# A change to a kernel

A Trainium2 kernel in raw Bass for eight cores. Each change is traced through the code before it is run; then its result is given, and at the end why.

## The inputs

From the reference program:

~~~python
kernel_name = 'mk_seq_preln_d1_jaxref_1024_3f6bd9'
def setup_inputs(seed: int = 0):
    np.random.seed(seed)
    _w = jnp.asarray
    def _L0_attn_setup():
        import jax, jax.numpy as jnp
        import numpy as np
        import math
        DK = 1024
        key = jax.random.key(seed)
        k1, k2 = jax.random.split(key)
        x = jax.random.normal(k1, (4, 2048, 1024), dtype=jnp.float32)
        W = jax.random.normal(k2, (1024, 3 * DK), dtype=jnp.float32) * (1.0 / math.sqrt(1024))
        b = jnp.zeros((3 * DK,), dtype=jnp.float32)
        return {'x': x, 'W': W, 'b': b}
    _L0_attn_in = _L0_attn_setup()
    def _L0_ffn_setup():
        import jax, jax.numpy as jnp
        import numpy as np
        D = 1024
        F = 1024
        E = 8
        K = 2
        B, T = (2, 2048)
        def _moe_forward(x, router_w, w1, w2, shared_gate_up, shared_down, shared_gate_w):
            b, t, d = x.shape
            xf = x.reshape(-1, d)
            n = xf.shape[0]
            logits = xf @ router_w
            probs = jax.nn.softmax(logits, axis=-1)
            topw, topi = jax.lax.top_k(probs, K)
            combine = jnp.zeros((n, E), dtype=probs.dtype).at[jnp.arange(n)[:, None], topi].add(topw)
            h = jax.nn.silu(jnp.einsum('nd,edf->nef', xf, w1))
            ye = jnp.einsum('nef,efd->ned', h, w2)
            routed = jnp.einsum('ne,ned->nd', combine, ye)
            gu = xf @ shared_gate_up
            gate, up = (gu[:, :F], gu[:, F:])
            shared = jax.nn.silu(gate) * up @ shared_down
            shared = jax.nn.sigmoid(xf @ shared_gate_w) * shared
            return (routed + shared).reshape(b, t, d)
        key = jax.random.key(seed)
        ks = jax.random.split(key, 7)
        std = 0.02
        x = jax.random.normal(ks[0], (B, T, D), dtype=jnp.float32)
        router_w = jax.random.normal(ks[1], (D, E), dtype=jnp.float32) * std
        w1 = jax.random.normal(ks[2], (E, D, F), dtype=jnp.float32) * std
        w2 = jax.random.normal(ks[3], (E, F, D), dtype=jnp.float32) * std
        shared_gate_up = jax.random.normal(ks[4], (D, 2 * F), dtype=jnp.float32) * std
        shared_down = jax.random.normal(ks[5], (F, D), dtype=jnp.float32) * std
        shared_gate_w = jax.random.normal(ks[6], (D, 1), dtype=jnp.float32) * std
        return {'x': x, 'router_w': router_w, 'w1': w1, 'w2': w2, 'shared_gate_up': shared_gate_up, 'shared_down': shared_down, 'shared_gate_w': shared_gate_w}
    _L0_ffn_in = _L0_ffn_setup()
    _d = {
        "L0_attn_x": _L0_attn_in["x"],
        "L0_attn_W": _L0_attn_in["W"],
        "L0_attn_b": _L0_attn_in["b"],
        "L0_ffn_router_w": _L0_ffn_in["router_w"],
        "L0_ffn_w1": _L0_ffn_in["w1"],
        "L0_ffn_w2": _L0_ffn_in["w2"],
        "L0_ffn_shared_gate_up": _L0_ffn_in["shared_gate_up"],
        "L0_ffn_shared_down": _L0_ffn_in["shared_down"],
        "L0_ffn_shared_gate_w": _L0_ffn_in["shared_gate_w"],
    }
    _x0 = _d["L0_attn_x"]
    _d["L0_attn_x"] = jax.random.normal(jax.random.fold_in(jax.random.key(seed), 1), (2, 8192, 1024), dtype=_x0.dtype)
    del _x0
    return _d
~~~

## The kernel

This version passes the check below. Parts that the changes do not touch are left out, as marked.

~~~python
import numpy as np
import concourse.bass as bass
import concourse.mybir as mybir
from concourse.bass_utils import run_bass_kernel_spmd
F32 = mybir.dt.float32
BF16 = mybir.dt.bfloat16
U32 = mybir.dt.uint32
I32 = mybir.dt.int32
AF = mybir.ActivationFunctionType
ALU = mybir.AluOpType
AX = mybir.AxisListType
D = 1024
NT = 16
NKB = 8
SEQ = 8192
NEG_BIG = -9.0e15
EPS = 1e-5
CAP = 640
class Engine:
    def __init__(self, nc, name, other=None):
        self.sem = other.sem if other else nc.alloc_semaphore("s_" + name)
        self.n = 0
        self.q = []
        self.passed = {}
    def branch(self, nc, name, other=None):
        b = Engine(nc, name, other)
        b.passed = dict(self.passed)
        return b
    def wait(self, *tokens):
        for t in tokens:
            if t is None:
                continue
            sem, val = t
            if val <= 0 or self.passed.get(id(sem), 0) >= val:
                continue
            self.passed[id(sem)] = val
            self.q.append(lambda e, s=sem, v=val: e.wait_ge(s, v))
    def do(self, fn, *tokens):
        self.wait(*tokens)
        self.n += 1
        self.q.append(lambda e, f=fn, s=self.sem: f(e).then_inc(s, 1))
        return (self.sem, self.n)
    def quiet(self, fn, *tokens):
        self.wait(*tokens)
        self.q.append(fn)
    def dma(self, fn, slot, *tokens):
        self.wait(*tokens)
        slot.n += 16
        self.q.append(lambda e, f=fn, s=slot.sem: f(e).then_inc(s, 16))
        return (slot.sem, slot.n)
def in_pieces(queue, slot, n, out, src, *tokens):
    w, v = out.shape[-1] // n, src.shape[-1] // n
    for i in range(n):
        k = queue.dma(lambda e, i=i: e.dma_start(out=out[:, i * w:(i + 1) * w], in_=src[:, i * v:(i + 1) * v]), slot,
                      *tokens)
    return k
class Slot:
    def __init__(self, nc, name, other=None):
        self.sem = other.sem if other else nc.alloc_semaphore("d_" + name)
        self.n = 0
def build_program():
    nc = bass.Bass("TRN2", target_bir_lowering=False)
    def dram(name, shape, dty=F32, kind="ExternalInput"):
        return nc.dram_tensor(name, shape, dty, kind=kind).ap()
    xkv = dram("xkv", [SEQ, D])
    wqt = dram("wqt", [8, 128, 1024])
    wkt = dram("wkt", [8, 128, 1024])
    wvh = dram("wvh", [128, 8192])
    idenh = dram("idenh", [128, 128], BF16)
    bqk = dram("bqk", [128, 16])
# ... lines 71 to 79 left out
    G = dram("G", [7 * CAP + 2048, D], BF16, kind="Internal")
    R = dram("R", [6 * 128, D], kind="Internal")
    Y = dram("Y", [8 * CAP, D], kind="Internal")
    out = dram("out", [NT * 128, D], kind="ExternalOutput")
    base = (nc.sbuf_base + 63) // 64 * 64
    def at(name, cols, dty, off):
        return nc.alloc_sbuf_tensor_at(name, [128, cols], dty, offset=base + off)
    O = [at(f"O{t}", 1024, F32, 4096 * t) for t in range(NT)]
    QT = at("QT", 8 * 2048, BF16, 65536)
    XT = [at("XT0", 8192, BF16, 98304), at("XT1", 8192, BF16, 131072)]
    XN = [at("XN0", 8192, BF16, 114688), at("XN1", 8192, BF16, 147456)]
    M = at("M", 8192, BF16, 163840)
    WV = at("WV", 8192, BF16, 163840)
    xr = at("xr", 1024, F32, 188416)
    NP, NPT = 3, 2
    P = [at(f"P{i}", 1024, BF16, 192512 + 2048 * i) for i in range(NP)]
    xf = [at(f"xf{i}", 1024, BF16, 198656 + 2048 * i) for i in range(2)]
    PT = [at(f"PT{i}", 1024, BF16, 202752 + 2048 * i) for i in range(NPT)]
    zero = at("zero", 1024, BF16, 188416)
    mask = at("mask", 512, BF16, 206848)
    bvr = at("bvr", 512, BF16, 207872)
# ... lines 101 to 108 left out
    def small(name, cols, dty=F32):
        nbytes = (cols * (2 if dty == BF16 else 4) + 31) // 32 * 32
        t = at(name, cols, dty, small_at[0])
        small_at[0] += nbytes
        return t
    WQT = at("WQT", 8192, BF16, 0)
    WKT = at("WKT", 8192, BF16, 16384)
# ... lines 116 to 162 left out
    psum = lambda name: nc.alloc_psum_tensor(name, [128, 1024], F32)
# ... lines 164 to 169 left out
    SP = Engine(nc, "sp")
    POOL = Engine(nc, "pool")
    DVE = Engine(nc, "dve")
    ACT = Engine(nc, "act")
    PE = Engine(nc, "pe")
    def slots(name, k):
        return [Slot(nc, f"{name}{i}") for i in range(k)]
# ... lines 177 to 180 left out
    d_stage = {key: Slot(nc, "st_%s%d" % key) for key in stage}
    d_first = {key: Slot(nc, "fi_%s%d" % key) for key in stage if key[0] == "x" or key[0] == "O" and key[1] > 7}
    d_xr = slots("xr", 1)[0]
    d_turn = [slots("turn0", 8), slots("turn1", 8)]
    d_own = slots("own", 14)
    d_pt = slots("pt", NPT)
    d_sc = slots("sc", 2)
    d_zero = slots("zero", 1)[0]
    d_r, d_rb = slots("r", 6), slots("rb", 6)
    d_wv = slots("wv", 1)[0]
    d_at = slots("at", 2)
    d_xf = slots("xf", 2)
# ... lines 193 to 200 left out
    def ln_job(slot, row, key, xn, xt, xn_free=(), xt_free=(), load_after=()):
        return dict(slot=slot, row=row, key=key, xn=xn, xt=xt, xn_free=xn_free, xt_free=xt_free, load_after=load_after)
    def ln_load(jb, queue):
        buf = stage[jb["key"]]
        row = jb["row"]
        jb["in"] = in_pieces(queue, (d_first if queue is SP else d_stage)[jb["key"]], 2, buf, xkv[row:row + 128, :],
                             stage_free.get(jb["key"]), *jb["load_after"])
        stage_free[jb["key"]] = "loading"
    def ln_stats(jb):
        buf = stage[jb["key"]]
        z = ln_n[0] % 4
        ln_n[0] += 1
        jb["z"] = z
        DVE.do(lambda e: e.bn_stats(out=st[z][:, 0:6], in_=buf[:, 0:512]), jb["in"], rs_free[z])
        a = DVE.do(lambda e: e.bn_stats(out=st[z][:, 6:12], in_=buf[:, 512:1024]))
        jb["mv"] = DVE.do(lambda e: e.bn_aggr(out=mv[z], in_=st[z][:]), a)
    def rstd(z, a):
        b = ACT.do(lambda e: e.activation(out=rs[z][:, 0:1], in_=mv[z][:, 1:2], func=AF.Ln, bias=eps), a, k_eps)
        return ACT.do(lambda e: e.activation(out=rs[z][:, 1:2], in_=rs[z][:, 0:1], func=AF.Exp, scale=-0.5), b)
    def minus_mean(z, b):
        return DVE.do(lambda e: e.tensor_scalar(out=nb[z], in0=mv[z][:, 0:1], scalar1=rs[z][:, 1:2], scalar2=-1.0,
                                                op0=ALU.mult, op1=ALU.mult), b)
    def ln_norm(jb, on_dve):
# ... lines 224 to 236 left out
        if "next" in jb:
            ln_load(jb["next"], POOL)
    def ln_turn(jb):
        dst, src = jb["xt"], jb["xn"]
        jb["turned"] = SP.dma(lambda e: e.dma_start_transpose(dst, src), jb["slot"], jb["normed"],
                              *[f() for f in jb["xt_free"]])
    def ln_steps(jobs):
        out_ = []
        for i in range(len(jobs) + 2):
            if i < len(jobs):
                out_.append(lambda i=i: ln_stats(jobs[i]))
            if 0 <= i - 1 < len(jobs):
                out_.append(lambda i=i: ln_norm(jobs[i - 1], False))
            if 0 <= i - 2 < len(jobs):
                out_.append(lambda i=i: ln_turn(jobs[i - 2]))
        return out_
    block_done = {}
    proj_done = {}
    kv = {}
    own = {}
    xn_at = lambda z, j: XN[z][:, j * 1024:(j + 1) * 1024]
    xt_at = lambda z, j: XT[z][:].rearrange("p (h d n) -> p h d n", h=2, d=8)[:, j // 4, :,
                                                                             (j % 4) * 128:(j % 4) * 128 + 128]
    xo_at = lambda t: XT[1][:, (t // 2 % 4) * 2048:(t // 2 % 4) * 2048 + 2048].rearrange(
        "p (d n) -> p d n", d=8)[:, :, (t % 2) * 128:(t % 2) * 128 + 128]
    for j in range(8):
        kv[0, j] = ln_job(d_turn[0][j], j * 128, ("O", 8 + j), xn_at(0, j), xt_at(0, j))
    own_keys = [("x", 0), ("x", 1)] + [("O", t) for t in range(8, 12)] * 3
    for t in range(2, 16):
        own[t] = ln_job(d_own[t - 2], (t // 2) * 1024 + (t % 2) * 512, own_keys[t - 2], xn_at(1, (t - 2) % 8), xo_at(t),
                        [lambda t=t: own[t - 8]["turned"]] if t >= 10 else [],
                        [lambda t=t: proj_done[t // 2 - 4]] if t // 2 > 4 else [],
                        [(d_wk[7].sem, 16)] if t < 8 else [])
    keys1 = [("x", 0), ("x", 1), ("O", 15), ("O", 14), ("x", 0), ("x", 1), ("x", 0), ("x", 1)]
    for j in range(8):
        kv[1, j] = ln_job(d_turn[1][j], 1024 + j * 128, keys1[j], xn_at(1, j), xt_at(1, j),
                          [lambda j=j: own[j + 10 if j < 6 else j + 2]["turned"]], [lambda: proj_done[7]])
    for kb in range(2, NKB):
        z = kb % 2
        gone = lambda kb=kb: block_done[kb - 2]
        keys = [("x", 0), ("x", 1), ("Y%d" % z, 0), ("Y%d" % z, 1), ("x", 0), ("x", 1), ("x", 0), ("x", 1)]
        if kb >= 5:
            keys = [("x", 0), ("x", 1)] + [("O", t) for t in range(6)]
        for j in range(8):
            more = [lambda kb=kb, i=i: kv[kb, i]["normed"] for i in (2, 3)] if j >= 4 and kb < 5 else []
            kv[kb, j] = ln_job(d_turn[z][j], kb * 1024 + j * 128, keys[j], xn_at(z, j), xt_at(z, j), [gone], [gone] + more)
    for chain in ([kv[1, 0], kv[1, 4], kv[1, 6]], [kv[1, 1], kv[1, 5], kv[1, 7]],
                  *[[kv[0, j], own[j + 4], own[j + 8], own[j + 12]] for j in range(4)]):
        for p, q in zip(chain, chain[1:]):
            p["next"] = q
    for kb in range(1, 5):
        for i in range(2):
            kv[kb, 6 + i]["next"] = kv[kb + 1, i]
    for kb in range(2, 5):
        for i in range(2):
            kv[kb, i]["next"] = kv[kb, 4 + i]
            kv[kb, 4 + i]["next"] = kv[kb, 6 + i]
    for kb in range(5, NKB - 1):
        for j in range(8):
            kv[kb, j]["next"] = kv[kb + 1, j]
    k_bqk = SP.dma(lambda e: e.dma_start(out=bqk_sb[:], in_=bqk), d_const[0])
    z0 = DVE.do(lambda e: e.memset(bvs[:], 0.0))
    k_bv = None
    for i in range(4):
        h = i % 2
        k_bv = SP.dma(lambda e, i=i, h=h: e.dma_start(out=bvs[32 * i:32 * i + 1, :], in_=bvh[:, h * 512:h * 512 + 512]),
                      d_const[4 + i], z0)
    for j in range(4):
        ln_load(kv[0, j], SP)
    k_eps = DVE.do(lambda e: e.memset(eps, EPS))
    k_ones = DVE.do(lambda e: e.memset(ones[:], 1.0))
    for c in range(8):
        POOL.dma(lambda e, c=c: e.dma_start(out=WQT[:, c * 1024:(c + 1) * 1024], in_=wqt[c]), d_wq[c])
        POOL.dma(lambda e, c=c: e.dma_start(out=WKT[:, c * 1024:c * 1024 + 512], in_=wkt[c][:, 0:512]), d_wq[c])
    for c in range(8):
        POOL.dma(lambda e, c=c: e.dma_start(out=WKT[:, c * 1024 + 512:c * 1024 + 1024], in_=wkt[c][:, 512:1024]),
                 d_wk[c])
    k_rw = POOL.dma(lambda e: e.dma_start(out=rwg[:], in_=rwgh), d_const[3])
    for h in range(2):
        k_sel = DVE.do(lambda e, h=h: e.memset(sel[h][:], 0.0))
    for i in range(4):
        k_sel = DVE.do(lambda e, i=i: e.memset(sel[i % 2][32 * i:32 * i + 1, :], 1.0), k_sel)
    DVE.do(lambda e: e.tensor_copy(bqk_bf[:], bqk_sb[:]), k_bqk)
    a = DVE.do(lambda e: e.tensor_tensor(out=bb[:], in0=bqk_sb[:, 0:8], in1=bqk_sb[:, 8:16], op=ALU.mult))
    k_bb = DVE.do(lambda e: e.tensor_copy(bb_bf[:], bb[:]), a)
    k_zero = DVE.do(lambda e: e.memset(zero[:], 0.0))
    first = ln_steps([kv[0, j] for j in range(4)])
    for s in first:
        s()
    for j in range(4, 8):
        ln_load(kv[0, j], SP)
    ln_load(own[2], SP)
    ln_load(own[3], SP)
    k_mask = SP.dma(lambda e: e.dma_start(out=mask[:], in_=maskh), d_const[1])
    k_iota = SP.dma(lambda e: e.dma_start(out=iota8[:], in_=iotah), d_const[2])
    k_tri = SP.dma(lambda e: e.dma_start(out=tri[:], in_=trih), d_tri)
    def evict_m(h, b, tok):
        dst = M[:, b * 1024 + h * 512:b * 1024 + h * 512 + 512]
        if b % 2:
            return ACT.do(lambda e: e.activation(out=dst, in_=bank[b], func=AF.Identity, scale=1.0 / 32.0), tok)
        return DVE.do(lambda e: e.tensor_scalar(out=dst, in0=bank[b], scalar1=1.0 / 32.0, scalar2=None,
                                                op0=ALU.mult), tok)
    def mm_m(h, b, c):
        return lambda e: e.matmul(bank[b], WQT[:, c * 1024 + b * 128:c * 1024 + b * 128 + 128],
                                  WKT[:, c * 1024 + h * 512:c * 1024 + h * 512 + 512], start=(c == 0), stop=(c == 7))
    tok = [None] * 8
    for c in range(8):
        PE.wait((d_wq[c].sem, 32))
        for b in range(8):
            if c == 7:
                tok[b] = PE.do(mm_m(0, b, c))
            else:
                PE.quiet(mm_m(0, b, c))
    m_free = [evict_m(0, b, tok[b]) for b in range(8)]
    more = ln_steps([kv[0, j] for j in range(4, 8)] + [own[2], own[3]])
    for b in range(8):
        PE.wait(m_free[b])
        for c in range(8):
            PE.wait((d_wk[c].sem, 16))
            if c == 7:
                tok[b] = PE.do(mm_m(1, b, c))
            else:
                PE.quiet(mm_m(1, b, c))
        m_free[b] = evict_m(1, b, tok[b])
        for s in more[b * 2:b * 2 + 2]:
            s()
    for s in more[16:]:
        s()
    a = DVE.do(lambda e: e.tensor_copy(bvr[:], bvs[:]), *[(d_const[4 + i].sem, 16) for i in range(4)])
    k_bvr = DVE.do(lambda e: e.tensor_tensor(out=bvr[64:128, :], in0=bvs[64:128, :], in1=bvr[64:128, :],
                                             op=ALU.subtract), a)
    k_e640 = DVE.do(lambda e: e.tensor_scalar(out=e640[:], in0=iota8[:], scalar1=float(CAP), scalar2=None,
                                              op0=ALU.mult), k_iota)
    k_taken = [DVE.do(lambda e: e.tensor_copy(taken[:], e640[:]), k_e640)]
    k_Mv, k_Ma = m_free[6], m_free[7]
    PE.wait(m_free[0], m_free[1], m_free[2], k_bb, k_ones)
    for o, W_, s0 in ((0, WKT, 0), (1, WQT, 8)):
        for d in range(8):
            for c in range(8):
                fn = lambda e, d=d, c=c, o=o, W_=W_, s0=s0: e.matmul(
                    bank[o][:, d:d + 1], W_[:, c * 1024 + d * 128:c * 1024 + d * 128 + 128],
                    bqk_bf[:, s0 + c:s0 + c + 1], start=(c == 0), stop=(c == 7))
                if d == 7 and c == 7:
                    k_uw = PE.do(fn)
                else:
                    PE.quiet(fn)
    for c in range(8):
        fn = lambda e, c=c: e.matmul(bank[2][:, 0:1], ones[:], bb_bf[:, c:c + 1], start=(c == 0), stop=(c == 7))
        if c == 7:
            k_b0 = PE.do(fn)
        else:
# ... lines 388 to 402 left out
    def project(p):
        if p == 0:
            jobs = [kv[0, 0], kv[0, 4]]
            x4 = XT[0][:].rearrange("p (h d n) -> p h d n", h=2, d=8)
            rhs = lambda d: x4[:, :, d, 0:128]
            lhs = lambda d, a: x4[:, a, d, 0:128]
        else:
            jobs = [own[2 * p], own[2 * p + 1]]
            at0 = (p % 4) * 2048
            rhs = lambda d: XT[1][:, at0 + d * 256:at0 + d * 256 + 256]
            lhs = lambda d, a: XT[1][:, at0 + d * 256 + a * 128:at0 + d * 256 + a * 128 + 128]
        PE.wait(k_Mv, k_Ma, jobs[0]["turned"], jobs[1]["turned"])
        toks = []
        for d2 in range(8):
            i = ring_n[0] % 3
            ring_n[0] += 1
            PE.wait(ring_free[i])
            for d1 in range(8):
                fn = lambda e, d1=d1, d2=d2, i=i: e.matmul(
                    ring[i][:, 0:256], M[:, d1 * 1024 + d2 * 128:d1 * 1024 + d2 * 128 + 128], rhs(d1),
                    start=(d1 == 0), stop=(d1 == 7))
                if d1 == 7:
                    k = PE.do(fn)
                else:
                    PE.quiet(fn)
            dst = QT[:, d2 * 2048 + p * 256:d2 * 2048 + p * 256 + 256]
            if d2 % 2:
                ring_free[i] = ACT.do(lambda e, i=i, dst=dst, d2=d2: e.activation(
                    out=dst, in_=ring[i][:, 0:256], func=AF.Identity, bias=u_sb[:, d2:d2 + 1]), k, k_u)
            else:
                ring_free[i] = DVE.do(lambda e, i=i, dst=dst, d2=d2: e.tensor_scalar(
                    out=dst, in0=ring[i][:, 0:256], scalar1=u_sb[:, d2:d2 + 1], scalar2=None, op0=ALU.add), k, k_u)
            toks.append(ring_free[i])
        qt_ready[2 * p] = qt_ready[2 * p + 1] = toks
        PE.wait(misc_free[0], k_w)
        for a in range(2):
            for d in range(8):
                fn = lambda e, a=a, d=d: e.matmul(misc[:, a:a + 1], lhs(d, a), w_bf[:, d:d + 1],
                                                  start=(d == 0), stop=(d == 7))
                if a == 1 and d == 7:
                    k = PE.do(fn)
                else:
                    PE.quiet(fn)
        proj_done[p] = k
        misc_free[0] = sq_ready[2 * p] = sq_ready[2 * p + 1] = DVE.do(lambda e: e.tensor_scalar(
            out=s_q[:, 2 * p:2 * p + 2], in0=misc[:, 0:2], scalar1=b0, scalar2=None, op0=ALU.add), k, k_b0)
# ... lines 449 to 452 left out
    def halves(x):
        kb, t = units[x]
        return 1 if t == 2 * kb else 2
    p_free = [None, None, k_bvr]
    p_n = [0]
    def p_next():
        i = p_n[0] % NP
        p_n[0] += 1
        return i
    qk_tok, exp_tok, corr_tok, pt_tok, av_tok, o_tok, nm_tok = {}, {}, {}, {}, {}, {}, {}
    qk_last = {}
    def qk(x):
        kb, t = units[x]
        j = x % 2
        PE.wait(sp_free[j], sp_wait0[0] if x == 0 else None)
        PE.wait(*qt_ready[t])
        for h in range(halves(x)):
            PE.wait(*[kv[kb, h * 4 + i]["turned"] for i in range(4)])
            for d in range(8):
                fn = lambda e, d=d, h=h: e.matmul(
                    sp[j][:, h * 512:h * 512 + 512], QT[:, d * 2048 + t * 128:d * 2048 + t * 128 + 128],
                    XT[kb % 2][:, h * 4096 + d * 512:h * 4096 + d * 512 + 512], start=(d == 0), stop=(d == 7))
                if d == 7:
                    qk_tok[x] = PE.do(fn)
                else:
                    PE.quiet(fn)
        qk_last[t] = qk_tok[x]
    def softmax(x):
        kb, t = units[x]
        j, z = x % 2, x % 4
        n = 512 * halves(x)
        a = qk_tok[x]
        if t // 2 == kb:
            m = n - 512
            a = DVE.do(lambda e: e.tensor_tensor(out=sp[j][:, m:m + 512], in0=sp[j][:, m:m + 512], in1=mask[:],
                                                 op=ALU.add), a, k_mask)
        a = DVE.do(lambda e: e.reduce_max(lb[:, z:z + 1], sp[j][:, 0:n], axis=AX.X, negate=True), a)
        new = nm[:, 2 * t + kb % 2:2 * t + kb % 2 + 1]
        old = nm[:, 2 * t + (kb + 1) % 2:2 * t + (kb + 1) % 2 + 1]
        if kb == 0:
            a = DVE.do(lambda e: e.tensor_tensor(out=new, in0=lb[:, z:z + 1], in1=s_q[:, t:t + 1],
                                                 op=ALU.subtract), a, sq_ready[t])
        else:
            a = DVE.do(lambda e: e.scalar_tensor_tensor(out=new, in0=lb[:, z:z + 1], scalar=s_q[:, t:t + 1], in1=old,
                                                        op0=ALU.subtract, op1=ALU.min), a, nm_tok[t], corr_of.get(t))
        nm_tok[t] = a
        a = ACT.do(lambda e: e.activation(out=ebias[:, z:z + 1], in_=new, func=AF.Identity, bias=s_q[:, t:t + 1]), a)
        p = p_next()
        exp_tok[x] = ACT.do(lambda e: e.activation(out=P[p][:, 0:n], in_=sp[j][:, 0:n], func=AF.Exp,
                                                   bias=ebias[:, z:z + 1], accum_out=lsum[:, z:z + 1]),
                            a, p_free[p], o_tok.get(x - 4))
        sp_free[j] = exp_tok[x]
        if kb > 0:
            corr_tok[x] = ACT.do(lambda e: e.activation(out=corr[:, z:z + 1], in_=old, func=AF.Exp, scale=-1.0,
                                                        bias=new), ob_tok.get(x - 4))
            corr_of[t] = corr_tok[x]
            o_tok[x] = ACT.do(lambda e: e.activation(out=den[:, t:t + 1], in_=den[:, t:t + 1], func=AF.Identity,
                                                     scale=corr[:, z:z + 1], bias=lsum[:, z:z + 1]),
                              exp_tok[x], corr_tok[x], den_tok[t])
        else:
            o_tok[x] = ACT.do(lambda e: e.activation(out=den[:, t:t + 1], in_=lsum[:, z:z + 1], func=AF.Identity),
                              exp_tok[x])
        den_tok[t] = o_tok[x]
        nch = 4 * halves(x)
        i = x % NPT
        pt_tok[x] = SP.dma(lambda e: e.dma_start_transpose(
            PT[i][:].rearrange("q (i n) -> q i n", i=8)[:, 0:nch, :], P[p][:, 0:nch * 128]),
            d_pt[i], exp_tok[x], av_tok.get(x - NPT))
        p_free[p] = pt_tok[x]
    def av(x):
        kb, t = units[x]
        p, z = x % NPT, x % 4
        nch = 4 * halves(x)
        PE.wait(pt_tok[x])
        PE.wait(*[kv[kb, i]["normed"] for i in range(nch)])
        for h in range(2):
            i = ring_n[0] % 3
            ring_n[0] += 1
            PE.wait(ring_free[i])
            for c in range(nch):
                fn = lambda e, c=c, h=h, i=i: e.matmul(
                    ring[i], PT[p][:, c * 128:c * 128 + 128],
                    XN[kb % 2][:, c * 1024 + h * 512:c * 1024 + h * 512 + 512], start=(c == 0), stop=(c == nch - 1))
                if c == nch - 1:
                    k = PE.do(fn)
                else:
                    PE.quiet(fn)
            dst = O[t][:, h * 512:h * 512 + 512]
            if kb == 0:
                held = stage_free.get(("O", t)) if t > 7 else None
                assert held != "loading"
                ring_free[i] = DVE.do(lambda e, i=i, dst=dst: e.tensor_copy(dst, ring[i]), k, k_start, held)
            else:
                ring_free[i] = DVE.do(lambda e, i=i, dst=dst: e.scalar_tensor_tensor(
                    out=dst, in0=dst, scalar=corr[:, z:z + 1], in1=ring[i], op0=ALU.mult, op1=ALU.add),
                    k, corr_tok[x], o_half.get((t, h)))
            o_half[t, h] = ring_free[i]
        ob_tok[x] = ring_free[i]
        av_tok[x] = k
        if x == last_of_block[kb]:
            block_done[kb] = k
    ob_tok, den_tok, o_half, corr_of = {}, {}, {}, {}
    ret = {}
    xf_turned = {}
    lg_free = [None] * 2
    cg_ready = {}
    xr_free = [None]
    xf_free = [[], []]
    ohb_ready, scattered = {}, {}
    ohb_free, oh_free = [None, None], [None, None]
    place_tok = [None]
    xr_ready = {}
    k_wv = [None]
    qt_cols = lambda t: QT[:].rearrange("p (d n) -> p d n", d=8)[:, :, t * 128:t * 128 + 128]
    def load_xr(t):
        row = (t // 2) * 1024 + (t % 2) * 512
        xr_ready[t] = POOL.dma(lambda e: e.dma_start(out=xr[:], in_=xkv[row:row + 128, :]), d_xr, xr_free[0])
    def retire_a(t):
        i = t % 2
        a = DVE.do(lambda e: e.reciprocal(invl[:, i:i + 1], den[:, t:t + 1]), den_tok[t],
                   ret[t - 2]["ab"] if t > 1 else None)
        p = p_next()
        ab = ACT.do(lambda e: e.activation(out=P[p][:], in_=O[t][:], func=AF.Identity, scale=invl[:, i:i + 1]),
                    a, o_half[t, 0], o_half[t, 1], p_free[p])
        k = SP.dma(lambda e: e.dma_start_transpose(qt_cols(t), P[p][:]), d_at[i], ab, qk_last[t])
        p_free[p] = k
        ret[t] = dict(ab=ab, at=k)
    def retire_b(t):
        r = ret[t]
        PE.wait(r["at"], k_wv[0], k_bvr, k_sel)
        for h in range(2):
            b = ring_n[0] % 3
            ring_n[0] += 1
            PE.wait(ring_free[b])
            for d in range(8):
                PE.quiet(lambda e, d=d, h=h, b=b: e.matmul(
                    ring[b], QT[:, d * 2048 + t * 128:d * 2048 + t * 128 + 128],
                    WV[:, d * 1024 + h * 512:d * 1024 + h * 512 + 512], start=(d == 0), stop=False))
            k = PE.do(lambda e, h=h, b=b: e.matmul(ring[b], sel[h][:], bvr[:], start=False, stop=True))
            dst = O[t][:, h * 512:h * 512 + 512]
# ... lines 593 to 611 left out
        rs_free[z] = a
        xf_turned[t] = SP.dma(lambda e: e.dma_start_transpose(qt_cols(t), xf[f][:]), d_xf[f], a, k)
        r["xf"] = a
        r["row"] = x1
    def retire_c(t):
        i = t % 2
        PE.wait(xf_turned[t], k_rw, misc_free[0])
        if t < 6:
            stage_free["O", t] = POOL.dma(lambda e: e.dma_start(out=R[t * 128:(t + 1) * 128, :], in_=O[t][:]), d_r[t],
                                        ret[t]["row"], ret[t]["xf"])
        for d in range(8):
# ... lines 623 to 637 left out
        ex = ACT.do(lambda e: e.activation(out=e3[i][:, 2:3], in_=lg[i][:, 8:9], func=AF.Exp, scale=-1.0))
# ... lines 639 to 658 left out
    def retire_d(t):
# ... lines 660 to 676 left out
        oh_free[i] = b
        a = DVE.do(lambda e: e.tensor_copy(posu[:, 2 * t:2 * t + 2], pos[:, 2 * t:2 * t + 2]), b)
        for c in range(2):
            scattered[i] = POOL.dma(lambda e, c=c: e.indirect_dma_start(
                out=G[:, :], out_offset=bass.IndirectOffsetOnAxis(ap=posu[:, 2 * t + c:2 * t + c + 1], axis=0),
                in_=xf[i][:], in_offset=None), d_sc[i], a, ret[t]["xf"], k_zero)
        xf_free[i] = [scattered[i], xf_turned[t]]
    HB = at("HB", 8 * 2048, BF16, 98304)
    W1 = [at("W10", 8192, BF16, 131072), at("W11", 8192, BF16, 163840)]
    W2 = [at("W20", 8192, BF16, 147456), at("W21", 8192, BF16, 180224)]
    gu_at = [180224, 184320] + [4096 * i for i in range(6)]
    WGU = [at(f"WGU{i}", 2048, BF16, gu_at[i]) for i in range(8)]
    SG = [at(f"SG{i}", 512, BF16, (202752, 203776, 206848, 207872)[i]) for i in range(4)]
    gu_ready = {}
    def load_gu(fc, *after):
        gu_ready[fc] = in_pieces(POOL, d_gu[fc], 4, WGU[fc], wguh[fc], *after)
    sg_free = [None] * 4
    hb_ready = {}
    gu_done = {}
    gu_n = [0]
    def gate_up(fc, g):
        j = gu_n[0] % 2
        gu_n[0] += 1
        PE.wait(gu_ready[fc], sp_free[j], *[xf_turned[t] for t in range(4 * g, 4 * g + 4)])
        for part in range(2):
            for d in range(8):
                fn = lambda e, d=d, part=part: e.matmul(
                    sp[j][:, part * 512:part * 512 + 512],
                    WGU[fc][:, d * 256 + part * 128:d * 256 + part * 128 + 128],
                    QT[:, d * 2048 + g * 512:d * 2048 + g * 512 + 512], start=(d == 0), stop=(d == 7))
                if d == 7:
                    k = PE.do(fn)
                    if part == 0:
                        k0 = k
                else:
                    PE.quiet(fn)
        gu_done[fc] = k
        i = j if len(ret) < NT or "wv" not in ret[NT - 1] else 2 + j
        a = ACT.do(lambda e: e.activation(out=SG[i][:], in_=sp[j][:, 0:512], func=AF.Silu), k0, sg_free[i],
                   av_tok[n_units - 2], ret[NT - 1]["wv"] if i > 1 else None, exp_tok[n_units - 1])
        hb_ready[fc, g] = DVE.do(lambda e: e.tensor_tensor(
            out=HB[:, fc * 2048 + g * 512:fc * 2048 + g * 512 + 512], in0=SG[i][:], in1=sp[j][:, 512:1024],
            op=ALU.mult), k, a, block_done[6])
        sp_free[j] = hb_ready[fc, g]
        sg_free[i] = hb_ready[fc, g]
    first_steps = ln_steps([own[t] for t in range(4, NT)])
    last_steps = ln_steps([kv[1, j] for j in range(8)])
    project_at = [1, 3, 4, 5, 7, 8, 9]
    steps = []
    retire_at = {}
    for t in range(NT):
        x0 = (18, 20, 23, 25)[t] if t < 4 else units.index((t // 2, t)) + 3
        retire_at.setdefault(x0, []).append((retire_a, t))
        retire_at.setdefault(x0 + 2, []).append((retire_b, t))
        retire_at.setdefault(x0 + 5, []).append((retire_c, t))
        retire_at.setdefault(x0 + 6, []).append((retire_d, t))
    fillers = {72: [(0, 0)], 73: [(0, 1)], 74: [(0, 2), (1, 0)], 75: [(1, 1)], 76: [(1, 2)], 77: [(2, 0), (2, 1)], 78: [(2, 2)]}
    project(0)
    x = 0
    while x < n_units or x <= max(retire_at):
        if x < n_units:
            kb, t = units[x]
            qk(x)
            if kb == 0 and t in project_at:
                project(project_at.index(t) + 1)
                if t == project_at[-1]:
                    k_wv[0] = in_pieces(POOL, d_wv, 8, WV, wvh, proj_done[7])
        if 0 <= x - 2 < n_units:
            av(x - 2)
        if x < n_units:
            softmax(x)
        for step, t in sorted(retire_at.get(x, []), key=lambda v: (retire_d, retire_c, retire_b, retire_a).index(v[0])):
            step(t)
        if 10 <= x < 18:
            k_zero = POOL.dma(lambda e, ex=x - 10: e.dma_start(
                out=G[ex * CAP:(ex + 1) * CAP, :].rearrange("(s p) d -> p s d", p=128),
                in_=zero[:].unsqueeze(1).broadcast_to([128, CAP // 128, 1024])), d_zero, k_zero)
        if x == 18:
            xr_free[0] = k_zero
            load_xr(0)
        if x == 5:
            for j in range(4):
                ln_load(kv[1, j], POOL)
        for fc, g in fillers.get(x, []):
            gate_up(fc, g)
        if x < n_units:
            if kb == 0:
                n = -(-len(first_steps) // max(1, 8 - x)) if first_steps else 0
                for s in first_steps[:n]:
                    s()
                first_steps = first_steps[n:]
                if x >= 8:
                    n = -(-len(last_steps) // max(1, 15 - x))
                    for s in last_steps[:n]:
                        s()
                    last_steps = last_steps[n:]
            elif kb < NKB - 1:
                f, l = first_of_block[kb], last_of_block[kb]
                if x == f and kb == 4:
                    for j in range(2, 8):
                        ln_load(kv[5, j], POOL)
                if x == f + 1 and kb < 4:
                    for i in (2, 3):
                        jb = kv[kb + 1, i]
                        jb["load_after"] = [block_done[kb - 1]]
                        ln_load(jb, POOL)
                if x == f + 1:
                    steps = ln_steps([kv[kb + 1, j] for j in range(8)])
                if x > f:
                    end = l if l - f <= 3 else l - 1
                    n = -(-len(steps) // max(1, end + 1 - x))
                    for s in steps[:n]:
                        s()
                    steps = steps[n:]
        for fc in {70: [0, 1], 71: [2], 73: [3], 75: [4], 77: [5], 79: [6]}.get(x, []):
            load_gu(fc, stage_free["x", fc] if fc < 2 else stage_free["O", fc - 2])
        x += 1
    attn_av = av_tok[n_units - 1]
    last_turn = [xf_turned[t] for t in range(12, NT)]
    wv_done = ret[NT - 1]["wv"]
    a = DVE.do(lambda e: e.tensor_tensor(out=rk[:], in0=taken[:], in1=e640[:], op=ALU.subtract), k_taken[0], place_tok[0])
    a = DVE.do(lambda e: e.reduce_max(over, rk[:], axis=AX.X), a)
    k_flag = DVE.do(lambda e: e.tensor_scalar(out=flag[:], in0=over, scalar1=float(CAP), scalar2=None,
                                              op0=ALU.is_gt), a)
    pair = lambda v: v[:].rearrange("p (t c) -> p c t", c=2)
    a = DVE.do(lambda e: e.tensor_tensor(out=lohi[:, 0:NT], in0=pair(pos)[:, 0], in1=pair(pos)[:, 1], op=ALU.min),
               place_tok[0])
    k_lohi = DVE.do(lambda e: e.tensor_tensor(out=lohi[:, NT:2 * NT], in0=pair(pos)[:, 0], in1=pair(pos)[:, 1],
                                              op=ALU.max))
    w1_ready, w2_ready = {}, {}
    for fc in range(2):
        gate_up(fc, 3)
    load_gu(7, stage_free["O", 5])
    w1_ready[0] = in_pieces(POOL, d_w1[0], 8, W1[0], w1p[0], block_done[7])
    w2_ready[0] = in_pieces(POOL, d_w2[0], 8, W2[0], w2p[0], block_done[7])
    xn_ = at("xn", 5 * 1024, BF16, 196608)
    xt_first, xt_rest = at("xt0", 8 * CAP, BF16, 0), at("xt1", 8 * CAP, BF16, 75776)
    ident = at("ident", 128, BF16, 208896)
    d_xn, d_ident = slots("xn", 2)
    bank_bf = [b[:].bitcast(BF16) for b in bank]
    def load_rows(queue, ex, *after):
        return queue.dma(lambda e: e.dma_start(
            out=xn_[:].rearrange("p (s d) -> p s d", s=5),
            in_=G[ex * CAP:(ex + 1) * CAP, :].rearrange("(s p) d -> p s d", p=128)), d_xn, *after)
    def turn_rows(pe, act, s_, b, dst, *after):
        pe.wait(*after)
        for d in range(8):
            fn = lambda e, d=d: e.transpose(bank_bf[b][:, d * 128:d * 128 + 128],
                                            xn_[:, s_ * 1024 + d * 128:s_ * 1024 + d * 128 + 128], ident[:])
            if d < 7:
                pe.quiet(fn)
        k = pe.do(fn)
        return k, act.do(lambda e: e.activation(
            out=dst[:].rearrange("p (d n) -> p d n", d=8)[:, :, s_ * 128:s_ * 128 + 128],
            in_=bank_bf[b].rearrange("p (d n) -> p d n", d=8), func=AF.Identity), k)
    k_ident = SP.dma(lambda e: e.dma_start(out=ident[:], in_=idenh), d_ident, wv_done)
    rows_in = load_rows(SP, 0, scattered[0], scattered[1], *xf_free[0], *xf_free[1], *p_free, attn_av, sg_free[0],
                        sg_free[1])
    po_free4 = [ring_free[0], ring_free[1], ring_free[2], misc_free[0]]
    xt_tok = []
    for fc in range(8):
        for g in range(4):
            if (fc, g) not in hb_ready:
                gate_up(fc, g)
            if fc == 7 or (fc, g) == (6, 3):
                q = len(xt_tok)
# ... lines 843 to 848 left out
    def back(queue, turned, k, d_rb):
        return {t: queue.dma(lambda e, t=t: e.dma_start(out=O[t][:], in_=R[t * 128:(t + 1) * 128, :]), d_rb[t], k, *turned)
                for t in range(6)}
    DSP, DPOOL, DDVE, DACT, DPE = (q.branch(nc, "d" + n_) for q, n_ in zip((SP, POOL, DVE, ACT, PE),
# ... lines 853 to 857 left out
    sp_sh = list(sp_free)
    k_dw = DPOOL.dma(lambda e: e.dma_start(out=W2[1][:], in_=dwh), d_dwd, gu_done[0], gu_done[1],
                    xr_free[0], *[p_free[i] for i in range(NP)], attn_av)
    po_free = [ring_free[0], misc_free[0]]
# ... lines 862 to 866 left out
    for t in range(NT):
        j = t % 2
        DPE.wait(po_free[j], *[hb_ready[fc, t // 4] for fc in range(8)])
        for fc in range(8):
            for h in range(2):
                fn = lambda e, fc=fc, h=h, j=j, t=t: e.matmul(
                    po[j][:, h * 512:h * 512 + 512], HB[:, fc * 2048 + t * 128:fc * 2048 + t * 128 + 128],
                    W2[1][:, fc * 1024 + h * 512:fc * 1024 + h * 512 + 512], start=(fc == 0), stop=(fc == 7))
                if fc == 7 and h == 1:
                    k = DPE.do(fn)
                else:
                    DPE.quiet(fn)
        po_free[j] = o_done[t] = DDVE.do(lambda e, j=j, t=t: e.scalar_tensor_tensor(
            out=O[t][:], in0=po[j][:], scalar=g_sb[:, t:t + 1], in1=O[t][:], op0=ALU.mult, op1=ALU.add),
            k, *cg_ready[t], o_back.get(t))
    w1_rd[1] = DPOOL.dma(lambda e: e.dma_start(out=W1[1][:], in_=w1p[1]), d_w1d[1], wv_done)
    w2_free = [None, k]
    hb_free = k
    for ex in range(8):
        par = ex % 2
        if ex + 1 < 8:
            w2_rd[ex + 1] = DPOOL.dma(lambda e, ex=ex, par=par: e.dma_start(out=W2[1 - par][:], in_=w2p[ex + 1]),
                                        d_w2d[1 - par], w2_free[1 - par])
        DPE.wait(w1_rd[ex])
# ... lines 891 to 912 left out
        if ex + 2 < 8:
            w1_rd[ex + 2] = DPOOL.dma(lambda e, ex=ex, par=par: e.dma_start(out=W1[par][:], in_=w1p[ex + 2]),
                                        d_w1d[par], k)
        DPE.wait(w2_rd[ex])
        for t in range(NT):
            j = t % 2
            DPE.wait(po_free[j], *[hb_ready[fc, t // 4] for fc in range(8)])
            for fc in range(8):
                for h in range(2):
                    fn = lambda e, fc=fc, h=h, j=j, t=t, par=par: e.matmul(
                        po[j][:, h * 512:h * 512 + 512], HB[:, fc * 2048 + t * 128:fc * 2048 + t * 128 + 128],
                        W2[par][:, fc * 1024 + h * 512:fc * 1024 + h * 512 + 512], start=(fc == 0), stop=(fc == 7))
                    if fc == 7 and h == 1:
                        k = DPE.do(fn)
                    else:
# ... lines 928 to 931 left out
            if ex == 7:
                k_out = DSP.dma(lambda e, t=t: e.dma_start(out=out[t * 128:(t + 1) * 128, :], in_=O[t][:]), d_outd,
                               o_done[t])
        w2_free[par] = k
# ... lines 936 to 939 left out
    SSP, SPOOL, SDVE, SACT, SPE = (q.branch(nc, "", o_) for q, o_ in zip(
        (SP, POOL, DVE, ACT, PE), (DSP, DPOOL, DDVE, DACT, DPE)))
    hT = at("hT", 8 * CAP, BF16, 65536)
    ys = [at(f"ys{i}", 1024, F32, 86016 + 4096 * i) for i in range(3)]
    SW1 = [W1[0], at("SW11", 8192, BF16, 180224)]
# ... lines 945 to 950 left out
    H = CAP // 2
# ... lines 952 to 958 left out
    def load_w1(ex, *after):
        w1s[ex] = in_pieces(SPOOL, d_w1s[ex % 2], 8, SW1[ex % 2], w1p[ex], *after)
    def load_w2(ex, *after):
        w2s[ex] = in_pieces(SPOOL, d_w2s[ex % 2], 8, SW2[ex % 2], w2p[ex], *after)
    load_w1(1, gu_done[0], gu_done[1], xr_free[0], *p_free)
    load_w2(1, wv_done)
# ... lines 965 to 970 left out
    for ex in range(8):
# ... lines 972 to 975 left out
        for fc in range(8):
            j = fc % 2
            SPE.wait(sp_free[2 * j], sp_free[2 * j + 1])
            for d in range(8):
                for h in range(2):
                    fn = lambda e, d=d, h=h, fc=fc, i=i, j=j, xt_=xt_: e.matmul(
                        sp[j][:, h * 512:h * 512 + H], SW1[i][:, d * 1024 + fc * 128:d * 1024 + fc * 128 + 128],
                        xt_[:, d * CAP + h * H:d * CAP + h * H + H], start=(d == 0), stop=(d == 7))
                    if d == 7 and h == 1:
                        k1 = SPE.do(fn)
                    else:
                        SPE.quiet(fn)
            sp_free[2 * j] = sp_free[2 * j + 1] = SACT.do(lambda e, fc=fc, j=j: e.activation(
                out=hT[:, fc * CAP:(fc + 1) * CAP].rearrange("p (h n) -> p h n", h=2),
                in_=sp[j][:].rearrange("p (h n) -> p h n", h=2)[:, :, 0:H], func=AF.Silu), k1, k2)
            h_ready.append(sp_free[2 * j])
# ... lines 992 to 995 left out
        elif ex == 6:
            k_dw = in_pieces(SPOOL, d_dws, 8, SW1[0], dwh, k1)
        SPE.wait(w2s[ex])
        for s in range(CAP // 128):
            j = n % 2
            n += 1
            SPE.wait(po_free[j])
            for fc in range(8):
                SPE.wait(h_ready[fc])
                for h in range(2):
                    fn = lambda e, fc=fc, h=h, s=s, i=i, j=j: e.matmul(
                        po[j][:, h * 512:h * 512 + 512], hT[:, fc * CAP + s * 128:fc * CAP + s * 128 + 128],
                        SW2[i][:, fc * 1024 + h * 512:fc * 1024 + h * 512 + 512], start=(fc == 0), stop=(fc == 7))
                    if fc == 7 and h == 1:
                        k2 = SPE.do(fn)
                    else:
# ... lines 1012 to 1019 left out
            po_free[j] = a
            y_free[q] = SSP.dma(lambda e, q=q, ex=ex, s=s: e.dma_start(
                out=Y[ex * CAP + s * 128:ex * CAP + s * 128 + 128, :], in_=ys[q][:]), d_y[q], a)
            if ex < 7 and s < 4:
                if s == 0:
                    xt_tok = []
                for r_ in ((0, 1), (2,), (3,), (4,))[s]:
                    rows_out, sp_free[r_ % 4] = turn_rows(SPE, SACT, r_, r_ % 4, xt_rest, rows_in, sp_free[r_ % 4],
                                                          gu_done[7])
                    xt_tok.append(sp_free[r_ % 4])
                if s == 3 and ex < 6:
                    rows_in = load_rows(SSP, ex + 2, rows_out)
        if ex + 2 < 8:
# ... lines 1033 to 1036 left out
    def gather(t, side, rows, *after):
        b = (side * NT + t) % 6
        return b, SPOOL.dma(lambda e: e.indirect_dma_start(
            out=gb[b][:], out_offset=None, in_=Y[0:rows, :],
            in_offset=bass.IndirectOffsetOnAxis(ap=lohi[:, side * NT + t:side * NT + t + 1], axis=0)),
            d_g[b], g_free[b], rows_out, *after)
    o_done = {}
    def add_row(t, side, b, k):
        o_done[t] = SDVE.do(lambda e: e.scalar_tensor_tensor(
            out=O[t][:], in0=gb[b][:], scalar=clh[:, side * NT + t:side * NT + t + 1], in1=O[t][:],
            op0=ALU.mult, op1=ALU.add), k, k_clh, o_done.get(t), ret[t]["xf"], o_back.get(t))
        g_free[b] = o_done[t]
    for t in range(NT):
        b, k = gather(t, 0, 7 * CAP, *y_low, k_low, k_lohi)
        add_row(t, 0, b, k)
    SPE.wait(k_dw)
    for t in range(NT + 2):
        if t < NT:
# ... lines 1055 to 1057 left out
            for fc in range(8):
                for h in range(2):
                    fn = lambda e, fc=fc, h=h, j=j, t=t: e.matmul(
                        po[j][:, h * 512:h * 512 + 512], HB[:, fc * 2048 + t * 128:fc * 2048 + t * 128 + 128],
                        SW1[0][:, fc * 1024 + h * 512:fc * 1024 + h * 512 + 512], start=(fc == 0), stop=(fc == 7))
                    if fc == 7 and h == 1:
                        k = SPE.do(fn)
                    else:
# ... lines 1066 to 1069 left out
        if t >= 2:
            b, k = gather(t - 2, 1, 8 * CAP, *y_free)
            add_row(t - 2, 1, b, k)
            k_out = SSP.dma(lambda e, t=t - 2: e.dma_start(out=out[t * 128:(t + 1) * 128, :], in_=O[t][:]), d_outs,
                            o_done[t - 2])
    SSP.wait(k_out)
    def run(e, main, one, other):
        for fn in main.q:
            fn(e)
        full = e.alloc_register("full")
        e.wait_ge(*k_flag)
        e.reg_load(full, flag[0:1, 0:1])
        with e.If_eq(full, 0):
            for fn in one.q:
                fn(e)
        with e.Else():
            for fn in other.q:
                fn(e)
    with nc.Block() as block:
        @block.sync
        def _(e):
            run(e, SP, SSP, DSP)
        @block.gpsimd
        def _(e):
            run(e, POOL, SPOOL, DPOOL)
        @block.vector
        def _(e):
            run(e, DVE, SDVE, DDVE)
        @block.scalar
        def _(e):
            run(e, ACT, SACT, DACT)
        @block.tensor
        def _(e):
            run(e, PE, SPE, DPE)
    return nc
def _tiles(c):
    return [c] + [s for s in range(4) if s != c]
def _mask_for(c):
    m = np.zeros((128, 512), np.float32)
    i = np.arange(128)[:, None]
    j = np.arange(128)[None, :]
    for n, s in enumerate(_tiles(c)):
        if s == c:
            m[:, n * 128:(n + 1) * 128] = np.where(j <= i, 0.0, NEG_BIG)
        elif s > c:
            m[:, n * 128:(n + 1) * 128] = NEG_BIG
    return m
def _prep_shared(W, b, router_w, w1, w2, sgu, sdown, sgw):
    f = lambda a: np.asarray(a, np.float32)
    W, b = f(W), f(b)
    rows = lambda a: np.ascontiguousarray(a.reshape(8, 128, -1).transpose(1, 0, 2).reshape(128, -1))
    wqt = np.ascontiguousarray(W[:, :1024].T).reshape(8, 128, 1024)
    wkt = np.ascontiguousarray(W[:, 1024:2048].T).reshape(8, 128, 1024)
    wvh = rows(W[:, 2048:3072])
    bqk = np.ascontiguousarray(np.concatenate([b[0:1024].reshape(8, 128).T, b[1024:2048].reshape(8, 128).T], 1))
    bvh = np.ascontiguousarray(b[2048:3072].reshape(1, 1024))
# ... lines 1126 to 1129 left out
    trih = np.triu(np.ones((128, 128), np.float32), 1)
    iotah = np.ascontiguousarray(np.broadcast_to(np.arange(8, dtype=np.float32), (128, 8)))
    return dict(wqt=wqt, wkt=wkt, wvh=wvh, bqk=bqk, bvh=bvh, rwgh=rwgh, w1p=w1p, w2p=w2p, wguh=wguh,
                dwh=rows(f(sdown)), iotah=iotah, trih=trih, idenh=np.eye(128, dtype=np.float32))
def kernel(L0_attn_x, L0_attn_W, L0_attn_b, L0_ffn_router_w, L0_ffn_w1, L0_ffn_w2,
# ... lines 1135 to 1155 left out
~~~

## The check

Each version is built for the chip and then run in the instruction-level simulator with its race detector on. The run must end, and the outputs must be finite and agree with the reference within bounds. A version can fail by a data race, a semaphore race, a deadlock, NaN or inf, wrong values, a read of memory that it has not written, or a refusal by the build. The simulator fills memory that was never written with NaN and refuses most reads of bytes that still belong to an earlier tile.

## Change 1, to the kernel above

~~~diff
--- before.py
+++ after.py
@@ -515,7 +515,7 @@
         den_tok[t] = o_tok[x]
         nch = 4 * halves(x)
         i = x % NPT
-        pt_tok[x] = SP.dma(lambda e: e.dma_start_transpose(
+        pt_tok[x] = ACT.dma(lambda e: e.dma_start_transpose(
             PT[i][:].rearrange("q (i n) -> q i n", i=8)[:, 0:nch, :], P[p][:, 0:nch * 128]),
             d_pt[i], exp_tok[x], av_tok.get(x - NPT))
         p_free[p] = pt_tok[x]
~~~

### Trace

1. The diff has one hunk. In `softmax`, the transposing DMA from `P[p][:, 0:nch * 128]` into `PT[i]` moves from the `SP` queue to the `ACT` queue. The slot `d_pt[i]`, the tokens `exp_tok[x]` and `av_tok.get(x - NPT)`, the shapes and `p_free[p]` stay the same. The transposes in `ln_turn`, `retire_a` and `retire_b` stay on `SP`.

2. Is the instruction legal on this queue? The Trainium skill, page "DMA: Bandwidth & Descriptors", allows the plain DMA transpose from SP or ACT, with a 2-byte dtype and an SBUF destination. `P` and `PT` are BF16 in SBUF. `PT0` sits at 202752 and `PT1` at 204800 from a 64-aligned base, both multiples of 32. The operands are legal.

3. Counts on `d_pt`. `Engine.dma` does `slot.n += 16` and leaves `self.n` alone, so ACT's own tokens keep their values. Unit 0 takes `d_pt[0]` to 16, unit 1 takes `d_pt[1]` to 16, unit 2 takes `d_pt[0]` to 32. Can two DMAs be in flight on one slot? Unit 2 waits for `av_tok[0]`, and `av(0)` begins with `PE.wait(pt_tok[x])` at 16. Unit 71 (the last, since the fillers begin at 72) is chained through `av_tok[69]` in the same way. Each wait can be met only by its own DMA.

4. Data order. The read of `P[p]` waits for `exp_tok[x]`. `wait` emits `wait_ge` on ACT's own semaphore, so the DMA is issued after the Exp completes. The overwrite of `PT[i]` waits for `av_tok[x-2]`, the last matmul that reads it. The next Exp into `P[p]` waits for `p_free[p]`, the DMA's full count. Those three tokens order every access.

5. Deadlock? ACT now blocks on `av_tok[x-2]`. The loop emits `qk(x)`, then `project`, then `av(x - 2)`, then `softmax(x)`. Everything PE needs up to `av(x-2)` was emitted before this wait, including `sp_free`, `ring_free`, `normed`, `turned`, `pt_tok[x-2]` and `qt_ready`. At x = 0 and 1 the token is None. At x = 3, `project(2)` puts its ACT evictions ahead of `softmax(3)`. Every token refers to an earlier emission, so no cycle can form.

6. Did SP lose a wait that a later SP DMA relied on? SP no longer passes `exp_tok` or `av_tok` in `softmax`.
- `ln_turn` names `normed` and `xt_free`. For kb ≥ 2 that includes `block_done[kb - 2]`, which follows the `qk` reads of `XT` on PE. For `kv[1, j]` it is `proj_done[7]`.
- `own[t]` with `t // 2 > 4` waits for `proj_done`. `own[8]` and `own[9]` write columns 0 to 2047 of `XT[1]`, which no earlier projection reads, since `project(0)` uses `XT[0]`.
- `retire_a` names `ab` and `qk_last[t]`. The `retire_b` transpose names `k` and `a`; the origin of `a` lies in lines left out.
- `load_rows` names `*p_free` and `attn_av`.
The printed lines show no gap here.

7. The warning of the page cited in step 2: transposes issued from SP and from ACT are two separate streams. In flight together they can silently corrupt both destinations, and the later one must wait for the earlier stream's full completion count. Before the change every printed `dma_start_transpose` was on SP. Does a token now keep the two streams apart?

At x = 0, `softmax(0)` issues the `PT[0]` transpose from ACT after `exp_tok[0]` only. `first_steps` has 3 × 12 = 36 entries and n = ceil(36/8) = 5: stats 4, stats 5, norm 4, stats 6, norm 5. At x = 1, n = ceil(31/7) = 5, and the first entry is `ln_turn(own[4])`. It waits for `normed` alone, because `t // 2` = 2 gives an empty `xt_free`. The `PT[1]` transpose of unit 1, emitted just before, waits for `exp_tok[1]` and `av_tok.get(-1)`, which is None.

Neither names `d_pt[1]` against `d_own[2]`. Even if `normed` of `own[4]` orders it after the issue of unit 0's transpose, issue is not completion. At x = 18 and later, `retire_a` adds `qt_cols(t)` transposes on SP, which wait for `ab` and `qk_last[t]` and not for `pt_tok[x]`. The two streams are unordered throughout the attention phase.

8. How does that show? The two DMAs touch different bytes (`PT[1]` and `XT[1]`, `P[1]` and `XN[1]`), so it is not an overlap of addresses. The Trainium skill describes wrong rows on the chip with a clean status. It does not say how the race detector reports the pair. What is shared and unguarded is the crossbar, used by two streams that no semaphore orders, which is nearest to a data race.

9. Weighing. Legality, semaphore counts, buffer order and deadlock all close. The one fault is the unordered pair of transpose streams, present in the program on every schedule from the first attention units. A race report should come before any comparison of values. Wrong values rank second. A pass remains possible if the crossbar is not tracked. The forecast is a failure reported as a race.

Verdict before the run: it fails with a data race (chance of passing: 36 in 100).

### Result

The version failed with a data race.

~~~text
RaceCondition: Serialization hazard (transpose DMA then transpose DMA): the earlier instruction completes at semaphore $167 >= 16 and engine Activation has only waited for $167 >= 0 when the current instruction issues; two descriptor streams (different issuing engines or SWDGE queues) may have crossbar transposes in flight at the same time. On trn2 both complete with status ok while whole source rows can land in the wrong columns of both destinations. Make that engine wait for the value the earlier instruction completes at, its full completion count: a smaller count, or waiting only until the earlier instruction has issued, is not enough.
Earlier instruction:
I-217 :  SP DmaTransposeAnt out=[dt.bfloat16@XT0_60_set+4224:[[8192, 128], [512, 8], [1, 128]]] in=[dt.bfloat16@XN0_62_set+5120:[[8192, 128], [1, 1024]]] tile_src_rows=16 tile_src_cols=128  update:S[d_turn05]+=16
Current instruction:
I-4173 : ACT DmaTransposeAnt out=[dt.bfloat16@PT0_72_set:[[1024, 128], [128, 4], [1, 128]]] in=[dt.bfloat16@P0_67_set:[[1024, 128], [1, 512]]] tile_src_rows=16 tile_src_cols=128  update:S[d_pt0]+=16
~~~

## Trying a fix

Step 7 found this fault. The message shows an earlier pair: the d_turn05 transpose of kv[0, 5] on SP, complete at $167 >= 16, against unit 0's d_pt0 transpose on Activation, waited to 0. Each stream's transposes need the other's full counts, both ways.

~~~diff
--- before.py
+++ after.py
@@ -199,4 +199,10 @@
     stage_free = {}
     ln_n = [0]
+    turns = {}
+    def turn(queue, slot, dst, src, *tokens):
+        others = [v for (q, _), v in turns.items() if q is not queue]
+        k = queue.dma(lambda e: e.dma_start_transpose(dst, src), slot, *tokens, *others)
+        turns[queue, slot] = k
+        return k
     def ln_job(slot, row, key, xn, xt, xn_free=(), xt_free=(), load_after=()):
         return dict(slot=slot, row=row, key=key, xn=xn, xt=xt, xn_free=xn_free, xt_free=xt_free, load_after=load_after)
@@ -239,6 +245,5 @@
     def ln_turn(jb):
         dst, src = jb["xt"], jb["xn"]
-        jb["turned"] = SP.dma(lambda e: e.dma_start_transpose(dst, src), jb["slot"], jb["normed"],
-                              *[f() for f in jb["xt_free"]])
+        jb["turned"] = turn(SP, jb["slot"], dst, src, jb["normed"], *[f() for f in jb["xt_free"]])
     def ln_steps(jobs):
         out_ = []
@@ -516,7 +521,6 @@
         nch = 4 * halves(x)
         i = x % NPT
-        pt_tok[x] = ACT.dma(lambda e: e.dma_start_transpose(
-            PT[i][:].rearrange("q (i n) -> q i n", i=8)[:, 0:nch, :], P[p][:, 0:nch * 128]),
-            d_pt[i], exp_tok[x], av_tok.get(x - NPT))
+        pt_tok[x] = turn(ACT, d_pt[i], PT[i][:].rearrange("q (i n) -> q i n", i=8)[:, 0:nch, :],
+                         P[p][:, 0:nch * 128], exp_tok[x], av_tok.get(x - NPT))
         p_free[p] = pt_tok[x]
     def av(x):
@@ -575,5 +579,5 @@
         ab = ACT.do(lambda e: e.activation(out=P[p][:], in_=O[t][:], func=AF.Identity, scale=invl[:, i:i + 1]),
                     a, o_half[t, 0], o_half[t, 1], p_free[p])
-        k = SP.dma(lambda e: e.dma_start_transpose(qt_cols(t), P[p][:]), d_at[i], ab, qk_last[t])
+        k = turn(SP, d_at[i], qt_cols(t), P[p][:], ab, qk_last[t])
         p_free[p] = k
         ret[t] = dict(ab=ab, at=k)
@@ -611,5 +615,5 @@
                                           bias=nb[z]), a, *xf_free[f])
         rs_free[z] = a
-        xf_turned[t] = SP.dma(lambda e: e.dma_start_transpose(qt_cols(t), xf[f][:]), d_xf[f], a, k)
+        xf_turned[t] = turn(SP, d_xf[f], qt_cols(t), xf[f][:], a, k)
         r["xf"] = a
         r["row"] = x1
~~~

Every printed transpose now waits for the latest full count on each slot of the other queue, so the streams alternate in emission order. All added tokens are emitted earlier, which closes no cycle. Slot counts and space stay unchanged, and each slot's reuse already follows its earlier completion. SP also regains the order behind exp_tok and av_tok through d_pt. What remains is a transpose in left-out lines or an unexpected semaphore report, so a pass is likely. Chance of passing: 88 in 100.

The patched version passed the check.

The run confirms that full-count waits both ways between the SP and ACT transposes clear the report and expose no second fault; the patched version was not run on a chip. The patch cures the fault and keeps the `PT` transposes on ACT. It gives up overlap between the two streams: ACT's later activations queue behind a transpose that waits for SP's. The four call sites were tested together, so none is proven alone. No other printed DMA transpose is left to mend.

## Why change 1 failed

The rule comes from the Trainium skill, page "DMA: Bandwidth & Descriptors": transposes issued from SP and from ACT are two streams, and the later one must wait for the earlier one's full completion count. In the passing kernel every printed `dma_start_transpose` ran on SP, one stream, so no such wait was needed. The page reports silent corruption of both destinations on trn2, so a chip is exposed too; whether this pair overlaps in time there is not run.

The trace in hindsight. Step 7 decided it. It named a later pair, `ln_turn(own[4])` against unit 1's `PT[1]` transpose, and did not test the turns emitted before the loop, where the reported pair begins. Its counts hold: 36 entries, ceil(36/8) = 5, ceil(31/7) = 5. Step 3's "Unit 71 (the last" was inferred from the fillers, since `units` is left out, and step 6 left the origin of the `retire_b` token `a` open. The result settles the doubt of steps 8 and 9: the detector tracks transpose streams and reports them as a race. The patched version passes with the moved transpose still on ACT, which bears out step 2 on the queue's legality.

To carry over. When a `dma_start_transpose` moves to another issuing engine while others stay behind, list every transpose on the old queue, starting with those emitted before the first moved one. Check that each pair across the two streams is separated by a wait on the full completion count.
